# A change to a kernel

A Trainium2 kernel in Tile for eight cores. Each change is traced through the code before it is run; then its result is given, and at the end why.

## The inputs

From the reference program:

~~~python
kernel_name = 'mk_flamingo_gated_d1_seqx_r4_a90fb8'
~~~

The reference program's inputs, by name, type and shape, before any split over the cores:

~~~text
x: bfloat16 [2, 1024, 256]
ctx_1024: bfloat16 [2, 77, 256]
g_xattn: bfloat16 [1]
g_ffn: bfloat16 [1]
L0_xattn_Wq: bfloat16 [256, 256]
L0_xattn_bq: bfloat16 [256]
L0_xattn_Wk: bfloat16 [256, 256]
L0_xattn_bk: bfloat16 [256]
L0_xattn_Wv: bfloat16 [256, 256]
L0_xattn_bv: bfloat16 [256]
L0_xattn_Wo: bfloat16 [256, 256]
L0_xattn_bo: bfloat16 [256]
L0_ffn_Wg: bfloat16 [256, 8]
L0_ffn_W1: bfloat16 [8, 256, 512]
L0_ffn_W2: bfloat16 [8, 256, 512]
L0_ffn_W3: bfloat16 [8, 512, 256]
~~~

## The kernel

This version passes the check below. Lines that stand in the diff are not repeated here, as marked.

~~~python
# ... lines 1 to 230 stand in the diff
~~~

## The check

Each version is built for the chip and then run in the instruction-level simulator with its race detector on. The run must end, and the outputs must be finite and agree with the reference within bounds. A version can fail by a data race, a semaphore race, a deadlock, NaN or inf, wrong values, a read of memory that it has not written, or a refusal by the build. The simulator fills memory that was never written with NaN and refuses most reads of bytes that still belong to an earlier tile. Tile gives a tile its slot at its first write; tiles of one tag take their slots in the order in which the code first writes them, while other ready work may be reordered; a deadlock over slots is found when the kernel is built.

## Change 1, to the kernel above

~~~diff
--- before.py
+++ after.py
@@ -1,230 +1,482 @@
-import numpy as np
 import concourse.bass as bass
-from concourse import mybir
-F32, F16, BF = mybir.dt.float32, mybir.dt.float16, mybir.dt.bfloat16
+from concourse import dve_ops, mybir
+from concourse.libnrt import PhysicalAddress, get_dma_mask_from_physical, logical_to_physical_core_id
+from concourse.kernels.custom_comms.operand import DstId, remote_transfer
+F32, F16, BF, I32 = mybir.dt.float32, mybir.dt.float16, mybir.dt.bfloat16, mybir.dt.int32
 ACT = mybir.ActivationFunctionType
 ALU = mybir.AluOpType
 AX = mybir.AxisListType
+PE, AC, DV, PL = mybir.EngineType.PE, mybir.EngineType.Activation, mybir.EngineType.DVE, mybir.EngineType.Pool
 def input_shard_spec():
     return {
         "x": ("core_a", ("core_b", "hbm"), None),
         "ctx_1024": ("core_a", None, None),
     }
+def phys(lg, parity):
+    return logical_to_physical_core_id(lg, parity, trn_type="TRN2")
 def kernel(tc, ins, outs):
     nc = tc.nc
     out = outs[0]
     x, ctx = ins["x"], ins["ctx_1024"]
-    S = 77
+    S, SP = 77, 80
     I = lambda n: ins["L0_" + n]
     mm = nc.tensor.matmul
-    const = np.zeros((128, 128 + 8), np.float32)
-    const[:, :128] = np.eye(128)
-    for p in range(128):
-        const[p, 128 + p // 16] = 0.25
-    cdram = nc.inline_tensor(const, name="consts")
+    TK = [slice(0, 128), slice(128, 256)]
+    ENG = {PE, AC, DV, PL}
     with (
         tc.sbuf_pool(name="sb", bufs=1) as sb,
         tc.sbuf_pool(name="wk", bufs=2) as wk,
-        tc.psum_pool(name="ps", bufs=8) as psp,
+        tc.psum_pool(name="pa", bufs=1) as psa,
     ):
-        def bank(dt=F32, n=512):
-            return psp.tile([128, n], dt, tag="b", name="b")
-        x_sb = sb.tile([128, 2, 256], BF, name="x_sb")
-        ctx_sb = sb.tile([S, 256], BF, name="ctx_sb")
-        cst = sb.tile([128, 136], F32, name="cst")
-        Wk = sb.tile([128, 2, 256], BF, name="Wk_")
-        Wv = sb.tile([128, 2, 256], BF, name="Wv_")
-        Wq = sb.tile([128, 2, 256], BF, name="Wq_")
-        Wo = sb.tile([128, 2, 256], BF, name="Wo_")
-        Wg = sb.tile([128, 2, 8], BF, name="Wg_")
-        bqk = sb.tile([128, 2, 2], BF, name="bqk")
-        bvo = sb.tile([128, 2, 256], BF, name="bvo")
-        gts = sb.tile([128, 2], BF, name="gts")
-        W1 = sb.tile([128, 8, 2, 512], BF, name="W1_")
-        W2 = sb.tile([128, 8, 2, 512], BF, name="W2_")
-        W3 = sb.tile([128, 8, 4, 256], BF, name="W3_")
+        def T(shape, dt, name):
+            return sb.tile(shape, dt, name=name)
+        acc = psa.tile([128, 512], F32, name="acc")
+        py2 = [psa.tile([128, 2, 256], F32, name=f"py{i}") for i in range(2)]
+        x_sb, ctx_sb = T([128, 2, 256], BF, "x_sb"), T([S, 256], BF, "ctx_sb")
+        Wk, Wv, Wq, Wo = (T([128, 2, 256], BF, n) for n in ("Wk_", "Wv_", "Wq_", "Wo_"))
+        Wg = T([128, 2, 9], BF, "Wg_")
+        bqk, bvo, gts = T([4, 128], BF, "bqk"), T([128, 2, 256], BF, "bvo"), T([128, 2], BF, "gts")
+        W1, W2, W3 = T([128, 8, 2, 512], BF, "W1_"), T([128, 8, 2, 512], BF, "W2_"), T([128, 8, 4, 256], BF, "W3_")
+        idh, tri, ones, wz = (T([128, 128], F16, n) for n in ("idh", "tri", "ones", "wz"))
+        hm8, hm = T([128, 8], F16, "hm8"), T([128, 8, SP], F16, "hm")
+        ioti, iotr = T([128, 256], I32, "ioti"), T([128, 256], F16, "iotr")
+        iotpi, iotp = T([128, 4], I32, "iotpi"), T([128, 4], F32, "iotp")
+        epsc, zero8 = T([128, 1], F32, "epsc"), T([128, 8], F32, "zero8")
+        Va = T([S, 16, 17], F16, "Va")
+        st, mv, rs = T([128, 4, 6], F32, "st"), T([128, 4, 2], F32, "mv"), T([128, 4], F32, "rs")
+        xn, xnT, xTr = T([128, 2, 256], F16, "xn"), T([128, 2, 2, 128], F16, "xnT"), T([128, 2, 2, 128], BF, "xTr")
+        qT, cT = T([128, 2, 2, 128], F16, "qT"), T([128, 2, S], F16, "cT")
+        bqkT, kt, Kbd = T([128, 4], F32, "bqkT"), T([128, 2, SP], F16, "kt"), T([128, 2, 8, SP], F16, "Kbd")
+        nm_, PT = T([128, 2, 16], BF, "nm_"), T([S, 2, 16, 128], F16, "PT")
+        x1, yn, tg = T([128, 2, 256], F16, "x1"), T([128, 2, 256], F16, "yn"), T([128, 2], F32, "tg")
+        WoT, boT = T([128, 2, 256], BF, "WoT"), T([128, 2, 128], BF, "boT")
+        Phi, Plo, ncs, lgX = T([128, 2, 9], F16, "Phi"), T([128, 2, 9], F16, "Plo"), T([128, 8], F32, "ncs"), T([128, 2, 9], F32, "lgX")
+        l9, lgt, top = T([128, 2, 9], F32, "l9"), T([128, 2, 8], F32, "lgt"), T([128, 2, 8], F32, "top")
+        M, R1 = T([128, 2, 8], F16, "M"), T([128, 2, 8], F32, "R1")
+        cnti, basei, cum = T([1, 8], I32, "cnti"), T([1, 8], I32, "basei"), T([128, 8], F32, "cum")
+        G, gm, GA = T([128, 2, 8], F32, "G"), T([128, 2, 2], F32, "gm"), T([128, 2, 2], F16, "GA")
+        m1, th, hit = T([128, 2, 8], F32, "m1"), T([128, 2], F32, "th"), T([128, 2], F32, "hit")
+        wA, wAh = T([128, 2, 2], F32, "wA"), T([128, 2, 2], F16, "wAh")
+        gsb, wsb = T([128, 2, 256], F16, "gsb"), T([128, 2, 256], F16, "wsb")
+        ypk, ysb = T([128, 2, 768], BF, "ypk"), T([128, 4, 256], BF, "ysb")
+        mine = T([128, 2, 256], BF, "mine")
+        every = [T([128, 8, 256], BF, f"every{t}") for t in range(2)]
         kc = lambda w: w.rearrange("(c p) n -> p c n", p=128)
-        nc.sync.dma_start(out=x_sb[:], in_=x[0].rearrange("(p t) d -> p t d", t=2))
-        nc.scalar.dma_start(out=ctx_sb[:], in_=ctx[0])
-        nc.gpsimd.dma_start(out=cst[:], in_=cdram[:, :])
-        nc.scalar.dma_start(out=Wk[:], in_=kc(I("xattn_Wk")[:, :]))
-        nc.sync.dma_start(out=Wv[:], in_=kc(I("xattn_Wv")[:, :]))
-        nc.sync.dma_start(out=Wq[:], in_=kc(I("xattn_Wq")[:, :]))
-        nc.scalar.dma_start(out=gts[:, 0:1], in_=ins["g_xattn"][:].partition_broadcast(128))
-        nc.scalar.dma_start(out=gts[:, 1:2], in_=ins["g_ffn"][:].partition_broadcast(128))
-        nc.scalar.dma_start(out=bqk[:, 0, :], in_=I("xattn_bq")[:].rearrange("(c p) -> p c", p=128))
-        nc.scalar.dma_start(out=bqk[:, 1, :], in_=I("xattn_bk")[:].rearrange("(c p) -> p c", p=128))
-        nc.gpsimd.dma_start(out=bvo[:, 0, :], in_=I("xattn_bv")[:].partition_broadcast(128))
-        nc.gpsimd.dma_start(out=bvo[:, 1, :], in_=I("xattn_bo")[:].partition_broadcast(128))
-        nc.sync.dma_start(out=Wo[:], in_=kc(I("xattn_Wo")[:, :]))
-        nc.sync.dma_start(out=Wg[:], in_=kc(I("ffn_Wg")[:, :]))
-        for e in range(8):
-            nc.sync.dma_start(out=W1[:, e], in_=kc(I("ffn_W1")[e]))
-            nc.sync.dma_start(out=W2[:, e], in_=kc(I("ffn_W2")[e]))
-            nc.sync.dma_start(out=W3[:, e], in_=kc(I("ffn_W3")[e]))
-        tg = sb.tile([128, 2], F32, name="tg")
-        nc.scalar.activation(tg[:], gts[:], ACT.Tanh)
-        idh = sb.tile([128, 128], F16, name="idh")
-        nc.vector.tensor_copy(idh[:], cst[:, 0:128])
-        idb = sb.tile([128, 128], BF, name="idb")
-        nc.vector.tensor_copy(idb[:], cst[:, 0:128])
-        bqkf = sb.tile([128, 2, 2], F32, name="bqkf")
-        nc.vector.tensor_copy(bqkf[:], bqk[:])
-        epsc = sb.tile([128, 1], F32, name="epsc")
-        nc.vector.memset(epsc[:], 1e-5)
-        cT = sb.tile([128, 2, S], BF, name="cT")
-        for c in range(2):
-            p = bank(BF, 1024)
-            nc.tensor.transpose(p[:, 0:S], ctx_sb[:, c * 128:(c + 1) * 128], idb[:S, :S])
-            nc.vector.tensor_copy(cT[:, c, :], p[:, 0:S])
-        Kbd = sb.tile([128, 2, 8, S], F16, name="Kbd")
-        for m in range(2):
-            p = bank()
-            for c in range(2):
-                mm(p[:, 0:S], lhsT=Wk[:, c, m * 128:(m + 1) * 128], rhs=cT[:, c, :], start=c == 0, stop=c == 1)
-            kt = wk.tile([128, S], F32, name="kt")
-            nc.vector.tensor_scalar(kt[:], p[:, 0:S], bqkf[:, 1, m:m + 1], None, ALU.add)
-            nc.vector.tensor_tensor(
-                out=Kbd[:, m],
-                in0=kt[:].unsqueeze(1).to_broadcast([128, 8, S]),
-                in1=cst[:, 128:136].unsqueeze(2).to_broadcast([128, 8, S]),
-                op=ALU.mult)
-        Va = sb.tile([S, 16, 17], F16, name="Va")
-        nc.vector.memset(Va[:], 1.0)
-        p = bank()
-        for c in range(2):
-            mm(p[:S, 0:256], lhsT=cT[:, c, :], rhs=Wv[:, c, :], start=c == 0, stop=c == 1)
-        nc.vector.tensor_tensor(
-            out=Va[:, :, 0:16], in0=p[:S, 0:256].rearrange("p (h d) -> p h d", d=16),
-            in1=bvo[:S, 0, :].rearrange("p (h d) -> p h d", d=16), op=ALU.add)
-        def layernorm(src, dst, nm):
-            st = wk.tile([128, 2, 6], F32, name="st" + nm)
-            mv = wk.tile([128, 2, 2], F32, name="mv" + nm)
-            rs = wk.tile([128, 2], F32, name="rs" + nm)
-            for t in range(2):
-                nc.vector.bn_stats(st[:, t, :], src[:, t, :])
-                nc.vector.bn_aggr(mv[:, t, :], st[:, t, :])
-            nc.scalar.activation(rs[:], mv[:, :, 1], ACT.Ln, bias=epsc[:])
-            nc.scalar.activation(rs[:], rs[:], ACT.Exp, scale=-0.5)
-            for t in range(2):
-                nc.vector.tensor_scalar(dst[:, t, :], src[:, t, :], mv[:, t, 0:1], rs[:, t:t + 1], ALU.subtract, ALU.mult)
-        def transpose_tok(src, dst):
-            for t in range(2):
-                p = bank(F16, 1024)
-                for c in range(2):
-                    nc.tensor.transpose(p[:, c * 128:(c + 1) * 128], src[:, t, c * 128:(c + 1) * 128], idh[:])
-                nc.vector.tensor_copy(dst[:, :, t * 128:(t + 1) * 128], p[:, 0:256].rearrange("p (c n) -> p c n", c=2))
-        xn = sb.tile([128, 2, 256], F16, name="xn")
-        layernorm(x_sb, xn, "1")
-        xnT = sb.tile([128, 2, 256], F16, name="xnT")
-        transpose_tok(xn, xnT)
-        xr = sb.tile([128, 2, 256], F32, name="xr")
-        for t in range(2):
-            nc.vector.scalar_tensor_tensor(
-                out=xr[:, t, :], in0=bvo[:, 1, :], scalar=tg[:, 0:1], in1=x_sb[:, t, :], op0=ALU.mult, op1=ALU.add)
-        qT = sb.tile([128, 2, 256], F16, name="qT")
-        for m in range(2):
-            p = bank()
-            for c in range(2):
-                mm(p[:, 0:256], lhsT=Wq[:, c, m * 128:(m + 1) * 128], rhs=xnT[:, c, :], start=c == 0, stop=c == 1)
-            nc.vector.tensor_scalar(qT[:, m, :], p[:, 0:256], bqkf[:, 0, m:m + 1], None, ALU.add)
-        nm_ = sb.tile([128, 2, 16], BF, name="nm_")
-        x1 = sb.tile([128, 2, 256], F32, name="x1")
-        for t in range(2):
-            tk = slice(t * 128, (t + 1) * 128)
-            for g in range(4):
+        def evac(eng, dst, src):
+            if eng == "a":
+                nc.scalar.activation(dst, src, ACT.Identity)
+            else:
+                nc.vector.tensor_copy(dst, src)
+        with (
+            tc.psum_pool(name="ps", bufs=5) as psp,
+            tc.manual_schedule(engines=ENG),
+        ):
+            def bank():
+                return psp.tile([128, 512], F32, tag="b", name="b")
+            def dummies(n):
+                for _ in range(n):
+                    mm(acc[:, 0:128], lhsT=wz[:], rhs=wz[:], start=True, stop=True)
+            nc.sync.dma_start(out=x_sb[:], in_=x[0].rearrange("(t p) d -> p t d", t=2))
+            nc.scalar.dma_start(out=ctx_sb[:], in_=ctx[0])
+            nc.scalar.preload_act_table_set("natural_log_exp_and_others")
+            nc.sync.dma_start(out=Wk[:], in_=kc(I("xattn_Wk")[:, :]))
+            nc.sync.dma_start(out=Wq[:], in_=kc(I("xattn_Wq")[:, :]))
+            nc.gpsimd.dma_start(out=bqk[2:4, :], in_=I("xattn_bk")[:].rearrange("(c p) -> c p", p=128))
+            nc.gpsimd.dma_start(out=bqk[0:2, :], in_=I("xattn_bq")[:].rearrange("(c p) -> c p", p=128))
+            nc.sync.dma_start(out=Wo[:], in_=kc(I("xattn_Wo")[:, :]))
+            nc.sync.dma_start(out=Wv[:], in_=kc(I("xattn_Wv")[:, :]))
+            nc.sync.dma_start(out=Wg[:, :, 0:8], in_=kc(I("ffn_Wg")[:, :]))
+            for e in range(8):
+                nc.sync.dma_start(out=W1[:, e], in_=kc(I("ffn_W1")[e]))
+                nc.sync.dma_start(out=W2[:, e], in_=kc(I("ffn_W2")[e]))
+                nc.sync.dma_start(out=W3[:, e], in_=kc(I("ffn_W3")[e]))
+            nc.vector.memset(wz[:], 0.0)
+            nc.vector.memset(ones[:], 1.0)
+            nc.vector.memset(hm8[:], 0.25)
+            nc.vector.memset(epsc[:], 1e-5)
+            nc.vector.memset(zero8[:], 0.0)
+            nc.vector.memset(Wg[:, :, 8:9], 1.0 / 256)
+            nc.vector.memset(Va[:], 1.0)
+            for i in range(2):
+                nc.vector.memset(py2[i][:], 0.0)
+            nc.gpsimd.affine_select(out=idh[:], in_=ones[:], compare_op=ALU.is_equal, fill=0.0, base=0,
+                                    pattern=[[-1, 128]], channel_multiplier=1)
+            nc.gpsimd.affine_select(out=hm8[:], in_=hm8[:], compare_op=ALU.is_ge, fill=0.0, base=0,
+                                    pattern=[[-16, 8]], channel_multiplier=1)
+            nc.gpsimd.affine_select(out=hm8[:], in_=hm8[:], compare_op=ALU.is_ge, fill=0.0, base=15,
+                                    pattern=[[16, 8]], channel_multiplier=-1)
+            nc.gpsimd.dma_start(out=bvo[:, 1, :], in_=I("xattn_bo")[:].partition_broadcast(128))
+            nc.gpsimd.dma_start(out=bvo[:, 0, :], in_=I("xattn_bv")[:].partition_broadcast(128))
+            nc.gpsimd.dma_start(out=gts[:, 0:1], in_=ins["g_xattn"][:].partition_broadcast(128))
+            nc.gpsimd.dma_start(out=gts[:, 1:2], in_=ins["g_ffn"][:].partition_broadcast(128))
+            nc.gpsimd.affine_select(out=tri[:], in_=ones[:], compare_op=ALU.is_ge, fill=0.0, base=0,
+                                    pattern=[[1, 128]], channel_multiplier=-1)
+            nc.gpsimd.iota(ioti[:], pattern=[[1, 256]], base=1, channel_multiplier=0)
+            nc.gpsimd.iota(iotpi[:], pattern=[[128, 4]], base=1, channel_multiplier=1)
+            nc.gpsimd.tensor_copy(iotr[:], ioti[:])
+            nc.gpsimd.tensor_copy(iotp[:], iotpi[:])
+            nc.scalar.activation(hm[:], hm8[:].unsqueeze(2).to_broadcast([128, 8, SP]), ACT.Identity)
+            dummies(18)
+            def stats(i, src):
+                nc.vector.bn_stats(st[:, i, :], src)
+                nc.vector.bn_aggr(mv[:, i, :], st[:, i, :])
+            def rstd(i):
+                nc.scalar.activation(rs[:, i:i + 1], mv[:, i, 1:2], ACT.Ln, bias=epsc[:])
+                nc.scalar.activation(rs[:, i:i + 1], rs[:, i:i + 1], ACT.Exp, scale=-0.5)
+            def norm(i, src, dst):
+                nc.vector.tensor_scalar(dst, src, mv[:, i, 0:1], rs[:, i:i + 1], ALU.subtract, ALU.mult)
+            def transp(src):
+                p = bank()
+                for c in range(2):
+                    mm(p[:, c * 128:(c + 1) * 128], lhsT=src[:, c * 128:(c + 1) * 128], rhs=idh[:], start=True, stop=True)
+                return p
+            def Q_mm(t):
+                p = bank()
+                for m in range(2):
+                    for c in range(2):
+                        mm(p[:, m * 128:(m + 1) * 128], lhsT=Wq[:, c, m * 128:(m + 1) * 128], rhs=xnT[:, t, c, :], start=c == 0, stop=c == 1)
+                nc.scalar.activation(qT[:, t, 0, :], p[:, 0:128], ACT.Identity, bias=bqkT[:, 0:1])
+                nc.vector.tensor_scalar(qT[:, t, 1, :], p[:, 128:256], bqkT[:, 1:2], None, ALU.add)
+            def smax(t, g):
                 p = bank()
                 m, h0 = g // 2, (g % 2) * 4
-                mm(p[:, 0:4 * S], lhsT=qT[:, m, tk], rhs=Kbd[:, m, h0:h0 + 4, :].rearrange("p h k -> p (h k)"), start=True, stop=True)
+                mm(p[:, 0:4 * S].rearrange("p (h k) -> p h k", k=S), lhsT=qT[:, t, m, :], rhs=Kbd[:, m, h0:h0 + 4, 0:S], start=True, stop=True)
                 nc.vector.tensor_reduce(
                     nm_[:, t, 4 * g:4 * g + 4], p[:, 0:4 * S].rearrange("p (h k) -> p h k", k=S), AX.X, ALU.max, negate=True)
-        for t in range(2):
-            tk = slice(t * 128, (t + 1) * 128)
-            PT = wk.tile([S, 16, 128], F16, name="PT")
-            av = bank()
-            for g in range(4):
+            def probs(t, g):
                 p = bank()
                 m, h0 = g // 2, (g % 2) * 4
                 for j in range(4):
                     h = 4 * g + j
                     sl = slice(j * 128, (j + 1) * 128)
-                    mm(p[:S, sl], lhsT=Kbd[:, m, h0 + j, :], rhs=qT[:, m, tk], start=True, stop=False)
-                    mm(p[:S, sl], lhsT=nm_[:, t, h:h + 1].to_broadcast([128, S]), rhs=idb[:], start=False, stop=True)
-                nc.scalar.activation(PT[:, 4 * g:4 * g + 4, :].rearrange("p h k -> p (h k)"), p[:S, :], ACT.Exp)
+                    mm(p[:S, sl], lhsT=Kbd[:, m, h0 + j, 0:S], rhs=qT[:, t, m, :], start=True, stop=False)
+                    mm(p[:S, sl], lhsT=nm_[:, t, h:h + 1].to_broadcast([128, S]), rhs=idh[:], start=False, stop=True)
+                nc.scalar.activation(PT[:, t, 4 * g:4 * g + 4, :].rearrange("p h k -> p (h k)"), p[:S, :], ACT.Exp)
+            def av_mm(t, g, av):
                 for j in range(4):
                     h = 4 * g + j
-                    mm(av[:, h * 17:(h + 1) * 17], lhsT=PT[:, h, :], rhs=Va[:, h, :], start=True, stop=True)
-            av3 = av[:, 0:272].rearrange("p (h d) -> p h d", d=17)
-            rc = wk.tile([128, 16], F32, name="rc")
-            nc.vector.reciprocal(rc[:], av3[:, :, 16])
-            o = wk.tile([128, 256], F16, name="o")
-            nc.vector.tensor_tensor(out=o[:].rearrange("p (h d) -> p h d", d=16), in0=av3[:, :, 0:16],
-                                    in1=rc[:].unsqueeze(2).to_broadcast([128, 16, 16]), op=ALU.mult)
-            pt = bank(F16, 1024)
-            for c in range(2):
-                nc.tensor.transpose(pt[:, c * 128:(c + 1) * 128], o[:, c * 128:(c + 1) * 128], idh[:])
-            oT = wk.tile([128, 256], F16, name="oT")
-            nc.vector.tensor_copy(oT[:], pt[:, 0:256])
-            po = bank()
-            for c in range(2):
-                mm(po[:, 0:256], lhsT=oT[:, c * 128:(c + 1) * 128], rhs=Wo[:, c, :], start=c == 0, stop=c == 1)
-            nc.vector.scalar_tensor_tensor(out=x1[:, t, :], in0=po[:, 0:256], scalar=tg[:, 0:1], in1=xr[:, t, :],
-                                           op0=ALU.mult, op1=ALU.add)
-        yn = sb.tile([128, 2, 256], F16, name="yn")
-        layernorm(x1, yn, "2")
-        ynT = sb.tile([128, 2, 256], F16, name="ynT")
-        transpose_tok(yn, ynT)
-        lgt = sb.tile([128, 2, 8], F32, name="lgt")
-        w = sb.tile([128, 2, 8], F16, name="w")
-        for t in range(2):
+                    mm(av[:, h * 17:(h + 1) * 17], lhsT=PT[:, t, h, :], rhs=Va[:, h, :], start=True, stop=True)
+            def o_part(av):
+                av3 = av[:, 0:272].rearrange("p (h d) -> p h d", d=17)
+                rc = wk.tile([128, 16], F32, name="rc")
+                nc.vector.reciprocal(rc[:], av3[:, :, 16])
+                o = wk.tile([128, 256], F16, name="o")
+                nc.vector.tensor_tensor(out=o[:].rearrange("p (h d) -> p h d", d=16), in0=av3[:, :, 0:16],
+                                        in1=rc[:].unsqueeze(2).to_broadcast([128, 16, 16]), op=ALU.mult)
+                return o
+            def oT_part(o, eng):
+                p = transp(o)
+                oT = wk.tile([128, 256], F16, name="oT")
+                evac(eng, oT[:], p[:, 0:256])
+                return oT
+            def logits_mm(oT):
+                p = bank()
+                for c in range(2):
+                    mm(p[:, 0:9], lhsT=boT[:, c, :], rhs=Wg[:, c, :], start=c == 0, stop=False)
+                for c in range(2):
+                    for i, P in enumerate((Phi, Plo)):
+                        mm(p[:, 0:9], lhsT=oT[:, c * 128:(c + 1) * 128], rhs=P[:, c, :], start=False, stop=c == 1 and i == 1)
+                return p
+            def top2(t, p):
+                nc.vector.scalar_tensor_tensor(out=l9[:, t, :], in0=p[:, 0:9], scalar=tg[:, 0:1], in1=lgX[:, t, :], op0=ALU.mult, op1=ALU.add)
+                nc.vector.scalar_tensor_tensor(out=lgt[:, t, :], in0=ncs[:], scalar=l9[:, t, 8:9], in1=l9[:, t, 0:8], op0=ALU.mult, op1=ALU.add)
+                nc.vector.max(top[:, t, :], lgt[:, t, :])
+                nc.vector.tensor_scalar(M[:, t, :], lgt[:, t, :], top[:, t, 1:2], None, ALU.is_ge)
+            def x1_mm(oT):
+                p = bank()
+                mm(p[:, 0:256], lhsT=idh[:], rhs=bvo[:, 1, :], start=True, stop=False)
+                for c in range(2):
+                    mm(p[:, 0:256], lhsT=oT[:, c * 128:(c + 1) * 128], rhs=Wo[:, c, :], start=False, stop=c == 1)
+                return p
+            def x1_ev(t, p):
+                nc.vector.scalar_tensor_tensor(out=x1[:, t, :], in0=p[:, 0:256], scalar=tg[:, 0:1], in1=x_sb[:, t, :],
+                                               op0=ALU.mult, op1=ALU.add)
+            stats(0, x_sb[:, 0, :])
             p = bank()
             for c in range(2):
-                mm(p[:, 0:8], lhsT=ynT[:, c, t * 128:(t + 1) * 128], rhs=Wg[:, c, :], start=c == 0, stop=c == 1)
-            nc.vector.tensor_copy(lgt[:, t, :], p[:, 0:8])
-            top = wk.tile([128, 8], F32, name="top")
-            nc.vector.max(top[:], lgt[:, t, :])
-            d = wk.tile([128, 1], F32, name="d")
-            nc.vector.tensor_tensor(out=d[:], in0=top[:, 0:1], in1=top[:, 1:2], op=ALU.subtract)
-            th = wk.tile([128, 1], F32, name="th")
-            nc.scalar.activation(th[:], d[:], ACT.Tanh, scale=0.5)
-            p1 = wk.tile([128, 2], F32, name="p1")
-            nc.vector.tensor_scalar(p1[:, 0:1], th[:], 0.5, 0.5, ALU.mult, ALU.add)
-            nc.vector.tensor_scalar(p1[:, 1:2], th[:], -0.5, 0.5, ALU.mult, ALU.add)
-            ma = wk.tile([128, 8], F32, name="ma")
-            nc.vector.tensor_scalar(ma[:], lgt[:, t, :], top[:, 0:1], p1[:, 0:1], ALU.is_equal, ALU.mult)
-            mb = wk.tile([128, 8], F32, name="mb")
-            nc.vector.tensor_scalar(mb[:], lgt[:, t, :], top[:, 1:2], p1[:, 1:2], ALU.is_equal, ALU.mult)
-            nc.vector.tensor_tensor(out=w[:, t, :], in0=ma[:], in1=mb[:], op=ALU.add)
-        acc = bank()
-        for e in range(8):
-            wb = bank()
+                mm(p[:, c * S:(c + 1) * S], lhsT=ctx_sb[:, c * 128:(c + 1) * 128], rhs=idh[:S, :S], start=True, stop=True)
+            nc.vector.tensor_copy(cT[:].rearrange("p c n -> p (c n)"), p[:, 0:2 * S])
+            rstd(0)
+            stats(1, x_sb[:, 1, :])
+            rstd(1)
+            norm(0, x_sb[:, 0, :], xn[:, 0, :])
+            pxr = [transp(x_sb[:, t, :]) for t in range(2)]
+            evac("a", xTr[:, 0].rearrange("p c n -> p (c n)"), pxr[0][:, 0:256])
+            pk = bank()
+            for m in range(2):
+                for c in range(2):
+                    mm(pk[:, m * S:(m + 1) * S], lhsT=Wk[:, c, m * 128:(m + 1) * 128], rhs=cT[:, c, :], start=c == 0, stop=c == 1)
+            pb = bank()
+            mm(pb[:, 0:4], lhsT=bqk[:], rhs=idh[:4, :4], start=True, stop=True)
+            nc.vector.tensor_copy(bqkT[:], pb[:, 0:4])
+            for m in range(2):
+                nc.vector.tensor_scalar(kt[:, m, 0:S], pk[:, m * S:(m + 1) * S], bqkT[:, 2 + m:3 + m], None, ALU.add)
+                nc.vector.tensor_tensor(
+                    out=Kbd[:, m, :, 0:S],
+                    in0=kt[:, m, 0:S].unsqueeze(1).to_broadcast([128, 8, S]),
+                    in1=hm[:, :, 0:S], op=ALU.mult)
+                if m == 0:
+                    norm(1, x_sb[:, 1, :], xn[:, 1, :])
+            p = transp(xn[:, 0, :])
+            evac("a", xnT[:, 0].rearrange("p c n -> p (c n)"), p[:, 0:256])
+            dummies(4)
+            Q_mm(0)
+            p = transp(xn[:, 1, :])
+            evac("a", xnT[:, 1].rearrange("p c n -> p (c n)"), p[:, 0:256])
+            evac("a", xTr[:, 1].rearrange("p c n -> p (c n)"), pxr[1][:, 0:256])
+            pw = bank()
+            for c in range(2):
+                for a in range(2):
+                    mm(pw[:, c * 256 + a * 128:c * 256 + (a + 1) * 128], lhsT=Wo[:, a, c * 128:(c + 1) * 128], rhs=idh[:], start=True, stop=True)
+            smax(0, 0)
+            smax(0, 1)
+            Q_mm(1)
+            evac("a", WoT[:].rearrange("p c n -> p (c n)"), pw[:])
+            smax(0, 2)
+            probs(0, 0)
+            smax(0, 3)
+            pv_ = bank()
+            for c in range(2):
+                mm(pv_[:S, 0:256], lhsT=cT[:, c, :], rhs=Wv[:, c, :], start=c == 0, stop=False)
+            mm(pv_[:S, 0:256], lhsT=idh[:S, :S], rhs=bvo[:S, 0, :], start=False, stop=True)
+            probs(0, 1)
+            nc.scalar.activation(Va[:, :, 0:16], pv_[:S, 0:256].rearrange("p (h d) -> p h d", d=16), ACT.Identity)
+            smax(1, 0)
+            pr = bank()
+            for a in range(2):
+                for c in range(2):
+                    mm(pr[:, a * 9:(a + 1) * 9], lhsT=WoT[:, c, a * 128:(a + 1) * 128], rhs=Wg[:, c, :], start=c == 0, stop=c == 1)
             for t in range(2):
-                mm(wb[:, t * 128:(t + 1) * 128], lhsT=w[:, t, e:e + 1].to_broadcast([128, 128]), rhs=idh[:], start=True, stop=True)
-            xw = wk.tile([128, 2, 256], F16, name="xw")
-            nc.vector.tensor_tensor(out=xw[:], in0=ynT[:], in1=wb[:, 0:256].unsqueeze(1).to_broadcast([128, 2, 256]), op=ALU.mult)
-            hT = wk.tile([128, 4, 256], BF, name="hT")
-            for hh in range(2):
-                pu, pv = bank(), bank()
-                for j in range(2):
-                    hs = slice((2 * hh + j) * 128, (2 * hh + j + 1) * 128)
+                for c in range(2):
+                    mm(pr[:, 18 + t * 9:27 + t * 9], lhsT=xTr[:, t, c, :], rhs=Wg[:, c, :], start=c == 0, stop=c == 1)
+            for c in range(2):
+                mm(pr[:, 36:45], lhsT=ones[:], rhs=Wg[:, c, :], start=c == 0, stop=c == 1)
+            for c in range(2):
+                mm(pr[:, 64 + c * 128:192 + c * 128], lhsT=bvo[:, 1, c * 128:(c + 1) * 128], rhs=idh[:], start=True, stop=True)
+            probs(0, 2)
+            nc.scalar.activation(Phi[:].rearrange("p a n -> p (a n)"), pr[:, 0:18], ACT.Identity)
+            nc.scalar.activation(lgX[:].rearrange("p t n -> p (t n)"), pr[:, 18:36], ACT.Identity)
+            nc.scalar.activation(ncs[:], pr[:, 36:44], ACT.Identity, scale=-1.0)
+            smax(1, 1)
+            probs(0, 3)
+            smax(1, 2)
+            nc.vector.tensor_scalar(tg[:], gts[:], 30.0, None, ALU.min)
+            nc.scalar.activation(tg[:], tg[:], ACT.Exp, scale=2.0)
+            smax(1, 3)
+            nc.vector.tensor_scalar(tg[:], tg[:], 1.0, None, ALU.add)
+            nc.vector.tensor_tensor(out=Plo[:].rearrange("p a n -> p (a n)"), in0=pr[:, 0:18], in1=Phi[:].rearrange("p a n -> p (a n)"), op=ALU.subtract)
+            nc.vector.reciprocal(tg[:], tg[:])
+            nc.vector.tensor_copy(boT[:].rearrange("p a n -> p (a n)"), pr[:, 64:320])
+            nc.vector.tensor_scalar(tg[:], tg[:], -2.0, 1.0, ALU.mult, ALU.add)
+            av0 = bank()
+            probs(1, 0)
+            av_mm(0, 0, av0)
+            av_mm(0, 1, av0)
+            probs(1, 1)
+            av_mm(0, 2, av0)
+            av_mm(0, 3, av0)
+            probs(1, 2)
+            o0 = o_part(av0)
+            av1 = bank()
+            av_mm(1, 0, av1)
+            probs(1, 3)
+            oT0 = oT_part(o0, "v")
+            av_mm(1, 1, av1)
+            lg0 = logits_mm(oT0)
+            px0 = x1_mm(oT0)
+            av_mm(1, 2, av1)
+            top2(0, lg0)
+            x1_ev(0, px0)
+            av_mm(1, 3, av1)
+            o1 = o_part(av1)
+            oT1 = oT_part(o1, "a")
+            stats(2, x1[:, 0, :])
+            rstd(2)
+            prk = bank()
+            mm(prk[:, 0:8], lhsT=tri[:], rhs=M[:, 0, :], start=True, stop=True)
+            nc.vector.tensor_tensor(out=R1[:, 0, :], in0=prk[:, 0:8], in1=M[:, 0, :], op=ALU.mult)
+            lg1 = logits_mm(oT1)
+            px1 = x1_mm(oT1)
+            norm(2, x1[:, 0, :], yn[:, 0, :])
+            top2(1, lg1)
+            mm(prk[:, 8:16], lhsT=tri[:], rhs=M[:, 1, :], start=True, stop=False)
+            mm(prk[:, 8:16], lhsT=ones[:], rhs=M[:, 0, :], start=False, stop=True)
+            for t in range(2):
+                mm(prk[:, 16:24], lhsT=ones[:], rhs=M[:, t, :], start=t == 0, stop=t == 1)
+            x1_ev(1, px1)
+            stats(3, x1[:, 1, :])
+            rstd(3)
+            nc.vector.tensor_scalar(cnti[:], prk[0:1, 16:24], 1.0, None, ALU.max)
+            nc.vector.tensor_tensor(out=R1[:, 1, :], in0=prk[:, 8:16], in1=M[:, 1, :], op=ALU.mult)
+            nc.vector.tensor_copy(cum[:], prk[:, 16:24])
+        with (
+            tc.sbuf_pool(name="mk", bufs=2) as mk,
+            tc.psum_pool(name="pm", bufs=1) as pm,
+            tc.manual_schedule(engines=ENG),
+        ):
+            kr = {}
+            for eng, vals in ((nc.tensor, (1,)), (nc.scalar, (1, 2, 4, 256, 260)), (nc.vector, (1, 4, 256, 260))):
+                kr[eng] = {v: eng.to_reg(v) for v in vals}
+            _, n_e = nc.values_load_multi_w_load_instructions(
+                cnti[0:1, 0:8], engines=[PE, AC, DV], min_val=1, max_val=256,
+                skip_runtime_bounds_check_because="a sum of a 0/1 mask over 256 tokens, at least 1")
+            def pat(eng, n, step, num):
+                k = kr[eng]
+                return [(k[1], n), (k[step] if step else 0, k[num]), (0, k[1]), (0, k[1])]
+            def shapes(e):
+                q = 3 * (e % 4)
+                rp = nc.tensor.shape_register(q)
+                nc.tensor.move_shape([rp], [pat(nc.tensor, n_e[e], 0, 1)])
+                ra = [nc.scalar.shape_register(q + i) for i in range(3)]
+                nc.scalar.move_shape(ra, [pat(nc.scalar, n_e[e], 256, 4), pat(nc.scalar, n_e[e], 260, 4), pat(nc.scalar, n_e[e], 256, 2)])
+                rd = [nc.vector.shape_register(q + i) for i in range(2)]
+                nc.vector.move_shape(rd, [pat(nc.vector, n_e[e], 256, 4), pat(nc.vector, n_e[e], 260, 4)])
+                return rp, ra, rd
+            def perm(e):
+                t_ = mk.tile([128, 2, 256], BF, name="perm", bufs=4)
+                for t in range(2):
+                    nc.vector.tensor_scalar(t_[:, t, :], iotr[:], R1[:, t, e:e + 1], None, ALU.is_equal)
+                return t_
+            def gather(e):
+                p = pm.tile([128, 2, 256], F32, tag="xg", name="pxg")
+                rp, ra, _ = R[e]
+                for c in range(2):
+                    for t in range(2):
+                        mm(p[:, c, :].shape_from_register(rp), lhsT=yn[:, t, c * 128:(c + 1) * 128],
+                           rhs=perms[e][:, t, :].shape_from_register(rp), start=t == 0, stop=t == 1)
+                g = mk.tile([128, 2, 256], BF, name="xg", bufs=3)
+                nc.scalar.activation(g[:].shape_from_register(ra[2]), p[:].shape_from_register(ra[2]), ACT.Identity)
+                return g
+            def up(W, e, g, tag):
+                p = pm.tile([128, 4, 256], F32, tag=tag, name="p" + tag)
+                rp = R[e][0]
+                for j in range(4):
                     for c in range(2):
-                        mm(pu[:, j * 256:(j + 1) * 256], lhsT=W1[:, e, c, hs], rhs=ynT[:, c, :], start=c == 0, stop=c == 1)
+                        mm(p[:, j, :].shape_from_register(rp), lhsT=W[:, e, c, j * 128:(j + 1) * 128],
+                           rhs=g[:, c, :].shape_from_register(rp), start=c == 0, stop=c == 1)
+                return p
+            def bcast(src, dst):
+                for k in range(2):
+                    for t in range(2):
+                        mm(acc[:, k * 256 + t * 128:k * 256 + (t + 1) * 128], lhsT=src[:, t, k:k + 1].to_broadcast([128, 128]),
+                           rhs=idh[:], start=True, stop=True)
+                nc.scalar.activation(dst[:].rearrange("p k n -> p (k n)"), acc[:], ACT.Identity)
+            def slots():
+                nc.vector.tensor_tensor_scan(G[:, 0, :], cum[:], zero8[:], 0.0, ALU.add, ALU.add)
+                nc.vector.tensor_tensor(out=cum[:], in0=G[:, 0, :], in1=cum[:], op=ALU.subtract)
+                nc.vector.tensor_scalar(basei[:], cum[0:1, :], 512.0, None, ALU.min)
+                nc.vector.tensor_tensor(out=G[:], in0=M[:], in1=cum[:].unsqueeze(1).to_broadcast([128, 2, 8]), op=ALU.mult)
+                nc.vector.tensor_tensor(out=G[:], in0=G[:], in1=R1[:], op=ALU.add)
+                nc.vector.tensor_reduce(gm[:, :, 0], G[:], AX.X, ALU.max)
+                nc.vector.tensor_reduce(gm[:, :, 1], G[:], AX.X, ALU.add)
+                nc.vector.tensor_tensor(out=gm[:, :, 1], in0=gm[:, :, 1], in1=gm[:, :, 0], op=ALU.subtract)
+                nc.vector.tensor_copy(GA[:], gm[:])
+            def diff(t):
+                nc.vector.scalar_tensor_tensor(out=th[:, t:t + 1], in0=top[:, t, 0:1], scalar=top[:, t, 1:2], in1=rs[:, 2 + t:3 + t],
+                                               op0=ALU.subtract, op1=ALU.mult)
+            def weights():
+                for t in range(2):
+                    nc.vector.tensor_scalar(m1[:, t, :], lgt[:, t, :], top[:, t, 0:1], None, ALU.is_equal)
+                for t in range(2):
+                    nc.vector.scalar_tensor_tensor(out=G[:, t, :], in0=G[:, t, :], scalar=gm[:, t, 0:1], in1=m1[:, t, :],
+                                                   op0=ALU.is_equal, op1=ALU.mult, accum_out=hit[:, t:t + 1])
+                nc.vector.tensor_scalar(hit[:], hit[:], -0.5, None, ALU.add)
+                nc.vector.tensor_tensor(out=hit[:], in0=hit[:], in1=th[:], op=ALU.mult)
+                nc.vector.tensor_scalar(wAh[:, :, 0], hit[:], 0.5, None, ALU.add)
+                nc.vector.tensor_scalar(wAh[:, :, 1], hit[:], -1.0, 0.5, ALU.mult, ALU.add)
+            ohs = {}
+            def onehot(b):
+                ab = []
+                for k, eng in enumerate((nc.vector, nc.vector)):
+                    o_ = mk.tile([128, 256], F16, name=f"oh{k}")
+                    eng.scalar_tensor_tensor(out=o_[:], in0=gsb[:, k, :], scalar=iotp[:, b:b + 1], in1=wsb[:, k, :],
+                                             op0=ALU.is_equal, op1=ALU.mult)
+                    ab.append(o_)
+                oh = ohs[b] = mk.tile([128, 256], F16, name="oh", bufs=4)
+                nc.gpsimd.tensor_tensor(out=oh[:], in0=ab[0][:], in1=ab[1][:], op=ALU.add)
+            R, xgs, hs, perms = {}, {}, {}, {}
+            perms[0] = perm(0)
+            norm(3, x1[:, 1, :], yn[:, 1, :])
+            R[0] = shapes(0)
+            xgs[0] = gather(0)
+            perms[1] = perm(1)
+            R[1] = shapes(1)
+            xgs[1] = gather(1)
+            slots()
+            for t in range(2):
+                diff(t)
+            _, base = nc.values_load_multi_w_load_instructions(
+                basei[0:1, 0:8], engines=[AC], min_val=0, max_val=512,
+                skip_runtime_bounds_check_because="clamped to 512")
+            perms[2] = perm(2)
+            for e in range(9):
+                if e < 8:
+                    rp, ra, rd = R[e]
+                    pu = up(W1, e, xgs[e], "u")
+                    su = mk.tile([128, 4, 260], BF, name="su")
+                    nc.scalar.activation(su[:, :, 0:256].shape_from_register(ra[1]), pu[:].shape_from_register(ra[0]), ACT.Silu)
+                    pv = up(W2, e, xgs[e], "v")
+                    if e + 2 < 8:
+                        R[e + 2] = shapes(e + 2)
+                        xgs[e + 2] = gather(e + 2)
+                    h = hs[e] = mk.tile([128, 4, 256], BF, name="hT")
+                    nc.vector.custom_op(dve_ops.TENSOR_TENSOR_REDUCE, out=h[:].shape_from_register(rd[0]),
+                                        in0=pv[:].shape_from_register(rd[0]), in1=su[:, :, 0:256].shape_from_register(rd[1]), s1=1.0)
+                    if e + 3 < 8:
+                        perms[e + 3] = perm(e + 3)
+                if e == 0:
+                    nc.scalar.activation(th[:], th[:], ACT.Tanh, scale=0.5)
+                    weights()
+                if e >= 1:
+                    f = e - 1
+                    py = py2[f % 2]
+                    rf = R[f][0]
                     for c in range(2):
-                        mm(pv[:, j * 256:(j + 1) * 256], lhsT=W2[:, e, c, hs], rhs=xw[:, c, :], start=c == 0, stop=c == 1)
-                su = wk.tile([128, 512], BF, name="su")
-                nc.scalar.activation(su[:], pu[:], ACT.Silu)
-                nc.vector.tensor_tensor(out=hT[:, 2 * hh:2 * hh + 2, :].rearrange("p j n -> p (j n)"), in0=su[:], in1=pv[:], op=ALU.mult)
+                        for j in range(4):
+                            mm(py[:, c, :].shape_from_register(rf), lhsT=W3[:, f, j, c * 128:(c + 1) * 128],
+                               rhs=hs[f][:, j, :].shape_from_register(rf), start=j == 0, stop=j == 3)
+                    nc.scalar.activation(ypk[:, :, bass.ds(base[f], 256)], py[:], ACT.Identity)
+                if e == 1:
+                    bcast(GA, gsb)
+                if e == 2:
+                    bcast(wAh, wsb)
+                if 3 <= e < 7:
+                    onehot(e - 3)
+            pt = [pm.tile([128, 4, 256], F32, tag="u", name="pt0")[:, 0, :], pm.tile([128, 4, 256], F32, tag="v", name="pt1")[:, 0, :],
+                  pm.tile([128, 2, 256], F32, tag="xg", name="pt2")[:, 0, :], py2[0][:, 0, :]]
+            for b in range(4):
+                for c in range(2):
+                    mm(pt[b][:, c * 128:(c + 1) * 128], lhsT=ypk[:, c, b * 128:(b + 1) * 128], rhs=idh[:], start=True, stop=True)
+                evac("av"[b % 2], ysb[:, b, :], pt[b])
             for t in range(2):
-                for j in range(4):
-                    mm(acc[:, t * 256:(t + 1) * 256], lhsT=hT[:, j, t * 128:(t + 1) * 128], rhs=W3[:, e, j, :],
-                       start=(e == 0 and j == 0 and t == 0), stop=(e == 7 and j == 3), skip_group_check=True)
-        mine = sb.tile([128, 512], BF, name="mine")
-        every = sb.tile([128, 8, 512], BF, name="every")
-        nc.vector.scalar_tensor_tensor(out=mine[:], in0=acc[:], scalar=tg[:, 1:2], in1=x1[:].rearrange("p t d -> p (t d)"),
-                                       op0=ALU.mult, op1=ALU.add)
-        with tc.collective(replica_groups=[list(range(8))], shared_outs=[every[:]], sems=1) as cc:
-            (recv,) = cc.sems
-            cc.remote_dma_broadcast_einops(every[:], mine[:], remote_sem=recv, repeat="R p f -> S p R f")
-            cc.wait_inc(recv, 16, acquire=[every[:]])
-        flat = out.rearrange("b s d -> (b s) d").rearrange("(r p t) d -> p r (t d)", r=8, t=2)
-        nc.sync.dma_start(out=flat, in_=every[:])
+                for b in range(4):
+                    mm(acc[:, t * 256:(t + 1) * 256], lhsT=ohs[b][:, TK[t]], rhs=ysb[:, b, :],
+                       start=b == 0 and t == 0, stop=b == 3, skip_group_check=True)
+            flat = out.rearrange("b s d -> (b s) d").rearrange("(r t p) d -> t p r d", r=8, t=2)
+            with tc.collective(replica_groups=[list(range(8))], shared_outs=[e[:] for e in every], sems=2) as cc:
+                for t in range(2):
+                    nc.vector.scalar_tensor_tensor(out=mine[:, t, :], in0=acc[:, t * 256:(t + 1) * 256], scalar=tg[:, 1:2],
+                                                   in1=x1[:, t, :], op0=ALU.mult, op1=ALU.add)
+                for arm in tc.SwitchCoreId([PL, mybir.EngineType.SP, AC], n=512):
+                    rank = arm.logical % 8
+                    lead = arm.logical - rank
+                    me, dst = arm.pa.phys, phys(lead, arm.node_id_4)
+                    if rank != 0:
+                        pa = PhysicalAddress.from_phys(dst)
+                        for t in range(2):
+                            cc.remote_dma_fused([remote_transfer(
+                                dst_ids=[DstId(rid=pa.rid, pnc=pa.pnc)],
+                                dma_engine_mask=get_dma_mask_from_physical(me, dst),
+                                remote_sem=cc.sems[t].sem,
+                                src=mine[:, t, :],
+                                dst=every[t][:, rank, :])])
+                    else:
+                        cc.wait_entry_barrier(synchronizes=[])
+                        for t in range(2):
+                            tot = sum(bin(get_dma_mask_from_physical(phys(lead + r, arm.node_id_4), me)).count("1")
+                                      for r in range(1, 8))
+                            cc.wait_inc(cc.sems[t], tot, acquire=[every[t][:]])
+                        for t in range(2):
+                            nc.scalar.dma_start(out=flat[t, :, 0, :], in_=mine[:, t, :])
+                        for t in range(2):
+                            nc.sync.dma_start(out=flat[t, :, 1:8, :], in_=every[t][:, 1:8, :])
~~~

### Trace

1. The diff in order.
- Imports and `phys`: physical core numbering for the final send.
- Input DMAs: tokens now `(t p)`; biases as rows in `bqk [4,128]`; `Wg` gains a ninth column.
- Constants: `idh`, `hm8`, `tri`, iotas made on GpSimd instead of loaded.
- PSUM: pool `pa` (acc, two py), `ps` with 5 slots of tag `b`, later `pm` with tags xg, u, v.
- Attention: rearranged under `manual_schedule`; logits derived algebraically.
- Experts: dense loop replaced by routed gather with `cnti`, `basei`, shape registers, `ypk`.
- Combine: one-hot matmuls into `acc`.
- Collective: broadcast replaced by sends to rank 0, semaphores `sems[0:2]`; only rank 0 writes `out`.

2. PSUM space. `acc` is 512 fp32, one bank; each py is 2×256 fp32, one bank: 3. With `ps` 5 that is 8. In the second block xg is 1 bank, u and v 4×256×4 = 4 KiB, two each: 5, again 8. No matmul there crosses a bank, since each writes within one 256-column row. SBUF is led by three 16 KiB weight arrays, far below the limit.

3. Do the five slots of `b` cycle? First tiles: ctx transpose, pxr0, pxr1, pk, pb. Next is `transp(xn[:, 0, :])`, with the ctx tile and pxr0 already drained in code order. `transp(xn[:, 1, :])` comes while pxr1 still waits for an ACT copy that stands after this tile's own ACT copy. Would it be forced into pxr1's slot? Slots come from a free pool, and pk and pb have all their readers earlier in code, so another slot is available. Later, `pr` lives long beside one smax or probs tile; around `lg0`, live tiles are av1, lg0, px0. The count stays within five.

4. Constants. `hm8` keeps p−16h ≥ 0 and 15+16h−p ≥ 0, hence 0.25 where h = p//16, as the old table. `tri[p,m]` is 1 for m ≥ p. Engines are legal: GpSimd touches only SBUF. `bqkT` columns 0:2 are bq and 2:4 are bk, matching `bqkT[:, 2 + m:3 + m]`.

5. Logits. Phi+Plo hold Wo·Wg9, lgX holds x·Wg9, boT the bias. `l9` is x1·Wg9; column 8 with 1/256 is the mean; adding `ncs`×mean gives centred logits. The missing rstd is positive, so order holds, and `diff` multiplies by `rs[:, 2 + t]`. The split into two fp16 parts keeps precision. `tg` becomes 1−2/(exp(2g)+1), which is tanh.

6. Accumulation bits. In `pr`, `prk`, and u, each group ends before the next `start=True` in that bank, so cleared bits harm no open sum, since the Trainium skill's PSUM page says a first matmul clears bits and not data. For the final `acc`, only b=0,t=0 starts; t=1's first matmul then finds clear bits in columns 256:512 and overwrites. Correct.

7. Ranks and slots. `R1[:,0]` is the inclusive rank times the mask; `R1[:,1]` adds block 0's count. `perm` compares with iotr 1..256. `cum` by scan minus itself is an exclusive base; G holds base+rank, 1-based. `gm` has the maximum and the remaining slot; fp16 holds integers to 512 exactly. `iotp[:, b]` is 128b+p+1, matching. The weight is 0.5±0.5·tanh(d/2), with `hit` telling which slot is the top expert.

8. Does `ypk` hold unwritten columns? Two choices per token give 512 slots. Expert f writes 256 columns from `base[f]` ≤ 512, ending at most at 768, the tile's width. Later experts overwrite the tail; the last has base+count = 512 and count ≤ 256, so 0:512 is covered. The excess columns of `py` read by the full `py[:]` come from the initial memset or an older expert: finite. The clamp of `cnti` to 1 for an empty expert gathers an all-zero column, and the next expert overwrites it; an empty last expert starts at 512, outside the read range.

9. Shape registers. At e, `shapes(e + 2)` uses quad (e+2)%4 while f = e−1 and e remain in use: quads for e=2 are 0, with 1 and 2 live. No overwrite; e=5 writes 3 while 0 and 1 are live. Patterns: PSUM stride 256×4, `su` stride 260×4, `g` stride 256×2, each with n columns. Partly written xg, su and hT are read with the same n.

10. Pool slots in the loop. `hT` has 2: hs[e] replaces hs[e−2], read at iteration e−1. xg has 3, with xgs[e+2] allocated after both uses of xgs[e]. perm has 4. `pu(e)` waits only for the Silu of e−1. pt0..pt2 reuse u, v, xg after e=7; `py2[0]` was last drained for f=6 at e=7, while f=7 uses py2[1]. No cycle or stale read appears.

11. VectorE and TensorE share banks through Tile's tracked dependencies, so `prk` and `acc` accesses are ordered. The `custom_op` has one PSUM input and one SBUF input, which is permitted; its definition is not printed, nor its accumulator handling.

12. Final send. For r in 1..7 each core sends `mine[:, t, :]` into `every[t][:, rank, :]`; rank 0 waits on `cc.sems[t]` for the summed mask bits. One semaphore per t means increments of one stream cannot fill the other's count, and the wait is for the full total, as the Trainium skill's DMA page requires. Rank 0 reads only 1:8 from `every`, and its own part from `mine`, so the unwritten row 0 is unused. `flat` is `(r t p)`, agreeing with the token layout.

13. Do ranks 1..7 need `out`? They no longer write it, whereas the old version wrote it on every core. How the check collects the output is not printed. The design names a lead deliberately, and no printed line shows the other copies are read; this remains the chief doubt.

14. Forecast: no certain fault follows from the lines. The riskiest access is the read of `ypk` 0:512, closed by consecutive bases ending at 512 and windows of 256. Remaining doubts are the uncollected outputs, the custom op and slot choice in step 3; a pass is more likely than not.

Verdict before the run: it passes the check (chance of passing: 71 in 100).

### Result

The version passed the check.

## Why change 1 passed

A near version read memory that it had not written, or went out of bounds:

~~~text
concourse.bass_interp.WorkerFailure: Worker process crashed during simulation: 1 (exit code 1), 2 (exit code 1), 3 (exit code 1), 4 (exit code 1), 5 (exit code 1), 6 (exit code 1), 7 (exit code 1), 8 (exit code 1)
Worker 1 raised RuntimeError: Attempt to read data for sbuf tensor hT_738 (id: 93) accessed memory that's partially uninitialized
(The other workers' errors are in this exception's `raised`, and on stderr.)
~~~

From that version to this one:

~~~diff
--- before.py
+++ after.py
@@ -325,5 +325,5 @@
                 return [(k[1], n), (k[step] if step else 0, k[num]), (0, k[1]), (0, k[1])]
             def shapes(e):
-                q = 3 * (e % 3)
+                q = 3 * (e % 4)
                 rp = nc.tensor.shape_register(q)
                 nc.tensor.move_shape([rp], [pat(nc.tensor, n_e[e], 0, 1)])
~~~

The easiest place to break is the reuse of shape registers in the expert loop. Iteration e runs `R[e + 2] = shapes(e + 2)`, and afterwards the W3 matmuls for `f = e - 1` read `hs[f][:, j, :].shape_from_register(rf)` with `rf = R[f][0]`. Four generations are therefore live: e−1, e, e+1 and e+2. `q = 3 * (e % 4)` gives them four distinct register groups.

With `e % 3`, e+2 and e−1 share a group. At e=1, `shapes(3)` rewrites group 0 before expert 0's W3 matmuls, which then take expert 3's count. `hT` was written only for expert f's own count, so a larger count reads columns never written. The near version's message names `hT_738` as partially uninitialized; the message does not name the instruction, but the W3 matmuls are the only instructions in the code that read `hT`. The collision recurs for e = 1 to 5, wherever `e + 2 < 8` and f exists.

The ScalarE and VectorE shapes of f have no later use, so only the TensorE register was harmed. The rule comes from the code: a register may be rewritten only after its last use in program order. A smaller count would instead leave columns of `py` stale, which the message does not show. Neither version was run on a chip.

The trace in hindsight. Step 9 decided it: it set `shapes(e + 2)` against "f = e−1 and e remain in use". Its samples recount correctly: e=2 writes group 0 with 1 and 2 live, and e=5 writes 3 with 0 and 1 live; e+1 holds the remaining group each time. 

Step 14 called the read of `ypk` the riskiest access, while the near run shows the register reuse was the tighter place.

The pass settles, for this check, step 13's doubt about ranks 1 to 7 not writing `out`, step 11's unprinted `custom_op` definition, and step 3's reliance on a free pool. Under strict rotation over five slots, the eighth tile, `transp(xn[:, 1, :])`, would have landed on pxr1's slot.

To carry over. When a software-pipelined loop reuses registers by a modulus, count the generations from the newest one written to the oldest one still read later; here e−1 to e+2 needs four.
